# A change to a kernel

A Trainium2 kernel in raw Bass. Each change is traced through the code before it is run; then its result is given, and at the end why.

## The inputs

From the reference program:

~~~python
kernel_name = 'mk_gnn_preln_d2_gnn_r8_5acd78'
~~~

The reference program's inputs, by name, type and shape:

~~~text
x: float32 [12500, 64]
src: int32 [212500]
dst: int32 [212500]
edge_attr_16: float32 [212500, 16]
edge_type_8: int32 [212500]
L0_gnn_edge_matrix: float32 [8, 4096]
L0_gnn_w_ih: float32 [192, 64]
L0_gnn_w_hh: float32 [192, 64]
L0_gnn_b_ih: float32 [192]
L0_gnn_b_hh: float32 [192]
L1_gnn_W_att1: float32 [144, 144]
L1_gnn_b_att1: float32 [144]
L1_gnn_W_att2: float32 [1, 144]
L1_gnn_b_att2: float32 [1]
L1_gnn_W_lin: float32 [64, 64]
L1_gnn_b_lin: float32 [64]
L1_gnn_W_ih: float32 [192, 64]
L1_gnn_b_ih: float32 [192]
L1_gnn_W_hh: float32 [192, 64]
L1_gnn_b_hh: float32 [192]
~~~

## The kernel

This version passes the check below. Parts that the changes do not touch are left out, as marked.

~~~python
import concourse.bass as bass
from concourse import mybir
from contextlib import ExitStack
P = 128
N_NODES = 12500
N_EDGES = 212500
HID = 64
ATTR = 16
TYPES = 8
GATES = 3 * HID
H1 = 2 * HID + ATTR
BANK = 512
N_WIN = -(-N_NODES // P)
NW = 4 * -(-N_WIN // 4)
# ... lines 15 to 18 left out
TILES = SLOTS // P
# ... lines 20 to 23 left out
NS = 4
BODY = GV * NS
VISITS = BODY * -(-(-(-N_EDGES // P) + N_WIN - 1) // BODY)
LOOPS = VISITS // BODY
CS = 6
# ... lines 29 to 37 left out
REC0 = 2
# ... lines 39 to 43 left out
PARTS = 3
PW = PARTS * H1 // 2
# ... lines 46 to 48 left out
BIAS = BIAS0 + HID + GATES + HID
# ... lines 50 to 53 left out
EPS = 1.0e-5
# ... lines 55 to 60 left out
STREAMS = 4
HALVES = 2
R_STEP = HALVES * 4 + 1
STREAM_TILES = TILES // (STREAMS * HALVES)
RANK_LOOPS = STREAM_TILES // NS
G_LOOPS = NW // 4
G_PAIRS = 10
PAIR_LOOPS = NW // 2 // G_PAIRS
H_SLOTS = 5
# ... lines 70 to 75 stand in the diff
        self.eng, self.sem = eng, sem
        self.base = self.k = self.i = self.per = 0
    def body(self, i, per):
        if not self.per:
            self.base += self.k
        self.i, self.per, self.k = i, per, 0
    def end_body(self):
        assert self.k == self.per, (self.k, self.per)
        self.k = 0
    def end_loop(self, n):
        self.base += n * self.per
        self.i = self.per = self.k = 0
# ... lines 88 to 93 left out
    def link(self, ins):
        self.need(self.do(ins))
def first(i):
    return isinstance(i, int) and i == 0
def build(nc, x, src, dst, attr, etype, edge_matrix, w_ih0, w_hh0, b_ih0, b_hh0,
          w_att1, b_att1, w_att2, b_att2, w_lin, b_lin, w_ih1, b_ih1, w_hh1, b_hh1, out):
    f32, i32, bf16, u16 = mybir.dt.float32, mybir.dt.int32, mybir.dt.bfloat16, mybir.dt.uint16
    ALU = mybir.AluOpType
    ACT = mybir.ActivationFunctionType
    AX = mybir.AxisListType
    ENG = mybir.EngineType
    ds = bass.ds
# ... lines 106 to 108 left out
    def sem(name):
        return ctx.enter_context(nc.semaphore(name))
# ... lines 111 to 121 left out
    with ctx:
# ... lines 123 to 126 left out
        p_d = dram("src_part", [P, NW * PW])
        xs_d = dram("x_kept", [P, NW * HID])
        h_d = dram("h_kept", [P, NW * HID])
        h0T_d = dram("h0_turned", [HID, NW * P])
        hT_d = dram("h_turned", [HID, NW * P])
# ... lines 132 to 134 left out
        xs = wide[:, 0:NW * HID].rearrange("p (w k) -> p w k", k=HID)
# ... lines 136 to 147 left out
        RING = 8700
        ring = sb("ring", [P, RING])
        ident = sb("ident", [P, P])
        iota = sb("iota", [P, P])
        ones = sb("ones", [P, P])
# ... lines 153 to 155 left out
        small = sb("small", [P, 512])
        zeros = sb("zeros", [P, 3 * ATTR])
        AT = sb("AT", [P, TYPES * HID])
        wst0 = sb("wst0", [P, HID + GATES])
# ... lines 160 to 162 left out
        wab = sb("wab", [P, 2 * H1])
# ... lines 164 to 172 left out
        eps_t = sb("eps_t", [P, 1])
# ... lines 174 to 186 left out
        seed = sb("seed", [P, HALVES * STREAMS, P])
        dbc = sb("dbc", [P, P])
        unsorted = sb("unsorted", [1, 1], i32)
        before = sb("before", [P, 1], i32)
        out_of_order = sb("out_of_order", [P, 1])
        at = [0]
        def part(t, n, limit):
            at[0] += n
            assert at[0] <= limit, at[0]
            return t[:, at[0] - n:at[0]]
# ... lines 197 to 208 left out
        src_T = scan
        swin_T = part(big, COLS // 2, NW * H1).bitcast(bf16)
        q_tab = big.rearrange("p (w j) -> p w j", j=H1)
# ... lines 212 to 233 left out
        h0m = ring[:, 6780:6780 + H_SLOTS * 2 * P].rearrange("p (s u n) -> p s u n", s=H_SLOTS, u=2)
        at[0] = 0
# ... lines 236 to 244 left out
        place_T = ring[:, 5100:5100 + TILES]
        at[0] = 0
# ... lines 247 to 254 left out
        at[0] = 0
# ... lines 256 to 262 left out
        C_mp = part(ring, CS * GV * PARTS // 2, RING).bitcast(bf16).rearrange("p (s u k) -> p s u k", s=CS, u=GV)
        C_raw, C_s, C_r, C_tm, C_pen, C_mo, C_mr, C_df, C_cr, C_mg, C_z, C_d, C_p = (marks(CS) for _ in range(13))
        C_zero, C_step = part(ring, GV, RING), part(ring, GV, RING)
        C_mn = part(ring, 1 + CS * GV, RING)
        at[0] = 0
        C_V = groups(h[:, :, :].rearrange("p w k -> p (w k)"), CS, ROW, NW * HID)
# ... lines 269 to 279 stand in the diff
        G_t = pairs(2 * HID)
        G_n, G_u, G_v, G_d, G_e = (pairs(HID) for _ in range(5))
        G_c = pairs(2 * HID)
        hm = big[:, 0:NW * P].rearrange("p (w n) -> p w n", n=P)
        has = part(ring, NW, RING)
# ... lines 285 to 287 left out
        bank = [banks[:, j * BANK:(j + 1) * BANK] for j in range(8)]
# ... lines 289 to 291 left out
        def by_window(j):
            return banks[:, j * BANK:(j + 2) * BANK].rearrange("p (u n) -> p u n", u=2)
        def two(b, k):
            return b[:, 0:2 * k].rearrange("p (u k) -> p u k", u=2)
        block = ctx.enter_context(nc.Block())
        own = {e: sem(f"{e}_step") for e in ("dve", "pool")}
        turns = {e: sem(f"{e}_turns") for e in ("dve", "pool", "pe", "act")}
        w_split, w_out, w_back, at_sub = sem("w_split"), sem("w_out"), sem("w_back"), sem("at_sub")
        r_T, r_c = sem("r_T"), sem("r_c")
        a_idx, s_is, s_kl, s_seed = sem("a_idx"), sem("s_is"), sem("s_kl"), sem("s_seed")
# ... lines 302 to 308 stand in the diff
        s_flagp, s_flag = sem("s_flagp"), sem("s_flag")
        d_step, d_attr, d_ready, d_sc, d_free, d_sent, d_back, d_ids = (
            sem(f"d_{k}") for k in ("step", "attr", "ready", "sc", "free", "sent", "back", "ids"))
        t_st, t_keep, a_g = sems("t_st", 2), sems("t_keep", 2), sems("a_g", NS)
# ... lines 313 to 323 stand in the diff
        b_pad, b_padout, b_sent = sem("b_pad"), sem("b_padout"), sem("b_sent")
        c_add, c_mn, c_N, c_kl, c_S, c_St, c_STc, c_pre, c_sp, c_pt, c_pc, c_MKt, c_df, c_cr, c_mg, c_d, c_p, c_W, c_ag, c_acc = (
            sem(f"c_{k}") for k in ("add", "mn", "N", "kl", "S", "St", "STc", "pre", "sp", "pt", "pc", "MKt", "df", "cr", "mg", "d", "p", "W", "ag", "acc"))
        c_raw, c_s, c_mm = sem("c_raw"), sem("c_s"), sem("c_mm")
# ... lines 328 to 335 stand in the diff
        N_CINIT = 8
        X_LOADS = [16, 32] + [0] * (CS - 2)
        H0_LOADS = [X_LOADS[j] + (16 * (NW // 2 // H_SLOTS) if j < H_SLOTS else 0) for j in range(CS)]
        C_LOADS = [H0_LOADS[j] + 16 * GV * C_LOOPS for j in range(CS)]
        def turn(eng, name):
            eng.sem_inc(turns[name], 1)
# ... lines 342 to 381 left out
        def run_ticks(eng, tick, depth, ch=None, per=0, ns=NS, loops=LOOPS):
            def body(i, slots, alive):
                for s in slots:
                    tick(i, s, {k: ((s - k) % ns, i if s >= k else i - 1) for k in range(depth) if alive(s, k)})
            def straight(i, slots, alive):
                body(i, slots, alive)
                if ch:
                    ch.base, ch.k = ch.base + ch.k, 0
            straight(0, range(ns), lambda s, k: s >= k)
            straight(1, range(ns), lambda s, k: True)
            if ch:
                ch.base -= 2 * per
            with eng.Fori(2, loops) as i:
                if ch:
                    ch.body(i, per)
                body(i, range(ns), lambda s, k: True)
                if ch:
                    ch.end_body()
            if ch:
                ch.end_loop(loops)
            straight(loops, range(depth - 1), lambda s, k: s < k)
        def written_out(tick, depth, n):
            for k in range(n + depth - 1):
                tick(k, {d: k - d for d in range(depth) if 0 <= k - d < n})
        def loop(eng, n, body, start=0):
            if start == 0:
                body(0)
                start = 1
            with eng.Fori(start, n) as i:
                body(i)
        def after(eng, s, t, j, back=0, slots=NS, incs=1):
# ... lines 413 to 415 left out
        def after_c(eng, s, t, j, back=0, incs=1):
            after(eng, s, t, j, back, CS, incs)
        def after_g(eng, s, t, j, back=0, incs=1):
            after(eng, s, t, j, back, G_PAIRS, incs)
        def after2(eng, s, t, j, back=0, incs=1):
            after(eng, s, t, j, back, 2, incs)
        @block.sync
        def _(sp):
# ... lines 424 to 476 left out
            def load_blocks(i):
                for j in range(2):
                    if not first(i):
                        sp.wait_ge(at_T, i * 2 * PARTS)
                    sp.dma_start(A_at[:, j, :].rearrange("p (t k) -> p t k", k=ATTR),
                                 at_src[ds(i * 2 + j, 1)].rearrange("a p t k -> (a p) t k")).then_inc(at_in[j], 16)
# ... lines 483 to 511 stand in the diff
                for s in range(NS):
                    r = regs(ENG.SP, wfirst, i * NS + s, TILES - GV, 1)
                    if not first(i):
                        sp.wait_ge(b_sc[s], 16 * GV * i)
                    sp.dma_start(B_at[:, s, :, :], attrT_t[ds(r[0], GV), :, :].rearrange("t k p -> k t p")).then_inc(b_in[s], 16)
            for k in range(EARLY):
                loop(sp, 4 * (k + 1), load_attrT, 4 * k)
# ... lines 519 to 525 stand in the diff
            sp.wait_ge(b_sent, 1)
            sp.wait_ge(b_padout, 32)
            sp.dma_start(wide[:, NW * HID:N_WIN * PW], p_d[:, NW * HID:N_WIN * PW]).then_inc(p_back, 16)
            sp.wait_ge(s_vtab, 2)
            def load_rows(i):
                for s in range(CS):
                    r = regs(ENG.SP, wtile, i * C_BODY + s * GV, TILES - 1)
                    after_c(sp, c_W, s, i, CS)
                    for u in range(GV):
                        sp.dma_start(C_V[:, s, u, :], tile_of(rows_t, r[u])).then_inc(c_in[s], 16)
            loop(sp, C_LOOPS, load_rows)
            n_w = 2 * G_PAIRS
            def back(c):
                sp.dma_start(hm[0:HID, c * n_w:(c + 1) * n_w, :].rearrange("p w n -> p (w n)"), hT_d[:, c * n_w * P:(c + 1) * n_w * P]).then_inc(c_in[c], 16)
                sp.dma_start(wide[:, c * n_w * HID:(c + 1) * n_w * HID], xs_d[:, c * n_w * HID:(c + 1) * n_w * HID]).then_inc(c_in[c], 16)
            def h_back(c):
                sp.dma_start(h[:, c * n_w:(c + 1) * n_w, :].rearrange("p w k -> p (w k)"), h_d[:, c * n_w * HID:(c + 1) * n_w * HID]).then_inc(c_in[c], 16)
# ... lines 543 to 548 left out
            for c in range(2, PAIR_LOOPS):
                back(c)
# ... lines 551 to 557 stand in the diff
            sp.wait_ge(s_final, 16 * (PAIR_LOOPS + 1))
        @block.gpsimd
        def _(pool):
# ... lines 561 to 563 left out
            g.memset(ones[:, :], 1.0).then_inc(s_const, 1)
            ch.link(g.memset(ident[:, :], 0.0))
            g.memset(eps_t[:, :], EPS).then_inc(s_const, 1)
# ... lines 567 to 599 left out
            def gather(i):
                for b in range(KEPT // GV):
# ... lines 602 to 607 left out
                    turn(pool, "pool")
                    for u in range(GV):
                        g.indirect_dma_start(
# ... lines 611 to 623 stand in the diff
                    after(pool, b_row, s, i, incs=2)
                    after(pool, b_pos, s, i, incs=2)
                    turn(pool, "pool")
# ... lines 627 to 692 left out
        def _(act):
# ... lines 694 to 703 left out
            for j, (_, n, _, outs) in enumerate(turned):
                for (lo, hi), to in outs:
                    a.copy(to, bank[j // 4][lo:hi, (j % 4) * P:(j % 4) * P + n]).then_inc(s_wcopied, 1)
# ... lines 707 to 713 stand in the diff
                for m in range(0, BLOCKS, 4):
                    c = min(4, BLOCKS - m)
                    last = a.copy(to[:, m:m + c, :], four(bank[4 + m // 4], P)[:, 0:c])
                last.then_inc(r_c, 1)
            std(1, slice(0, FIRST_W))
# ... lines 719 to 742 left out
            def pick(i, k=None):
                for s in range(NS):
# ... lines 745 to 749 left out
                    if k is not None and s < PARTS:
                        for j in range(2):
                            act.wait_ge(at_T, k * 2 * PARTS + 2 * s + j + 1)
                            if not first(k):
                                act.wait_ge(at_st[j * PARTS + s], 16 * k)
                            a.copy(A_atT[:, j, s, :], bank[6 + j][:, 0:P]).then_inc(at_cp, 1)
                        c = [n for n, pair in enumerate(PAIRS) if pair[0] == s]
                        for j in range(2):
                            act.wait_ge(at_cp, k * 2 * PARTS + 2 * s + j + 1)
                            act.dma_start(at_dst[ds(k * 2 + j, 1), :, c[0]:c[-1] + 1, :].rearrange("b q c p -> (b q) c p"),
                                          A_atT[:, j, s, :].unsqueeze(1).to_broadcast([P, len(c), P])).then_inc(at_st[j * PARTS + s], 16)
            pick(0)
            pick(1, 0)
# ... lines 763 to 801 stand in the diff
                    after(act, b_DT, s, i)
                    after(act, b_hr, s, i, NS)
                    a.copy(B_DT[:, s, :, :], four(bank_b[s % 2], P)).then_inc(b_DTc, 1)
# ... lines 805 to 815 left out
            def tick(i, s, stages):
# ... lines 817 to 835 left out
                if 0 in stages:
                    after_c(act, c_St, s, i)
                    after_c(act, c_mm, s, i, CS)
                    a.activation(C_STb[:, s, :, :], four(bank_b[0], P), ACT.Identity, bias=ones[:, 0:1], scale=-1.0).then_inc(c_STc, 1)
                if 2 in stages:
# ... lines 841 to 843 left out
                    a.copy(C_PT[0:PARTS * GV, t % 2, :], bank_b[1][0:PARTS * GV, 0:P]).then_inc(c_pc, 1)
            run_ticks(act, tick, 5, None, 0, CS, C_LOOPS)
# ... lines 846 to 862 stand in the diff
            mm = nc.tensor.matmul
            tr = nc.tensor.transpose
            pe.wait_ge(s_const, N_CONST)
            pe.wait_ge(s_w, 16 * N_WDMA)
            for j, (t, n, end, _) in enumerate(turned):
                tr(bank[j // 4][0:end, (j % 4) * P:(j % 4) * P + n], t, ident[0:n, 0:n]).then_inc(s_wT, 1)
            pe.wait_ge(s_wcopied, WCOPIES)
            mm(bank[5][:, 0:GATES], raw_lin, whh1T[:, :], start=True, stop=True).then_inc(s_fold, 1)
            pe.wait_ge(s_h, 1)
# ... lines 872 to 969 left out
            def rest(i, s):
# ... lines 971 to 1002 left out
            with pe.Fori(COUNT_LOOPS, COUNT_LOOPS + RANK_LOOPS) as i:
                sums0(i, True, True)
            with pe.Fori(COUNT_LOOPS + RANK_LOOPS, TILE_LOOPS) as i:
                sums0(i, True)
            with pe.Fori(TILE_LOOPS, LOOPS) as i:
# ... lines 1008 to 1053 stand in the diff
                    after(pe, b_D, s, i)
                    after(pe, b_DTc, s, i, 2)
                    for u in range(GV):
                        last = tr(bank_b[s % 2][:, u * P:(u + 1) * P], B_D[:, s, u, :], ident_b[:, :])
# ... lines 1058 to 1130 left out
            run_ticks(pe, tick, 6, None, 0, CS, C_LOOPS)
            pe.wait_ge(n_ones, 1)
            def update1(k, stages):
# ... lines 1134 to 1156 stand in the diff
            v = nc.vector
            ch = Chain(dve, own["dve"])
# ... lines 1159 to 1161 left out
            v.memset(xs[:, N_WIN - 1:NW, :], 0.0).then_inc(s_padded, 1)
            v.memset(before[:, :], 0).then_inc(s_padded, 1)
            v.memset(raw_lin, 0.0).then_inc(s_padded, 1)
            v.memset(wab[HID:P, :], 0.0).then_inc(s_padded, 1)
            v.memset(AT[HID:P, :], 0.0).then_inc(s_padded, 1)
            v.memset(t_hT[HID:P, :, :, :], 0.0).then_inc(s_padded, 1)
            v.memset(wst0[0:HID, 0:HID], 0.0).then_inc(s_padded, 1)
            v.memset(wst0[HID:P, GATES:BIAS0], 0.0).then_inc(s_padded, 1)
# ... lines 1170 to 1192 stand in the diff
            dve.wait_ge(c_in[1], X_LOADS[1])
            normalise(2, slice(FIRST_W, NW))
            def count(c, ids, out, w):
                c.link(v.tensor_scalar(out, ids, iota[:, ds(w, 1)], None, ALU.is_equal, ALU.add, accum_out=cnt[:, ds(w, 1)]))
# ... lines 1197 to 1221 left out
            total = brow[:, 0:BIAS]
# ... lines 1223 to 1449 left out
            def candidate(j, t, gates, sT, sV):
                after_g(dve, sT, t, j)
                ch.link(v.scalar_tensor_tensor(G_u[:, t % 2, :, :], G_t[:, t % 2, :, 0:HID], 1.0, gates[:, :, GATES:4 * HID], ALU.add, ALU.mult))
                v.scalar_tensor_tensor(G_v[:, t % 2, :, :], G_u[:, t % 2, :, :], 0.5, gates[:, :, 0:HID], ALU.mult, ALU.add).then_inc(sV, 1)
            def mix(j, t, hid, sN):
                after_g(dve, sN, t, j)
# ... lines 1456 to 1494 stand in the diff
                for s in range(NS):
                    r = regs(ENG.DVE, wtile, i * BODY + s * GV, TILES - 1)
                    kl = kl_all[:, ds(i * BODY + s * GV, GV)]
                    after(dve, b_DT, s, i, NS)
                    v.tensor_tensor(B_D[:, s, :, :], iota_b[:, :].unsqueeze(1).to_broadcast([P, GV, P]),
# ... lines 1500 to 1505 left out
                    ch.link(v.scalar_tensor_tensor(B_sh[:, s, :], B_rec[:, s, :, 1], -BIG, B_in[:, s, :], ALU.add, ALU.mult))
                    if not first(i):
                        dve.wait_ge(b_sc[s], 16 * GV * i)
                    v.tensor_copy(B_row[:, s, :, ROW_SRC], B_rec[:, s, :, 0]).then_inc(b_pos, 1)
                    v.tensor_scalar(B_pos[:, s, :], B_sh[:, s, :], BIG, None, ALU.add).then_inc(b_pos, 1)
# ... lines 1511 to 1517 stand in the diff
            visit_table(1)
            v.memset(acc[:, :, :], 0.0).then_inc(c_init, 1)
            v.memset(sel, 0.0).then_inc(c_init, 1)
            dve.wait_ge(c_init, 2)
            v.tensor_copy(sel[0:PARTS * GV, :].rearrange("p (u n) -> p u n", u=GV),
                          sel_a[:, :].unsqueeze(2).to_broadcast([PARTS * GV, GV, P])).then_inc(c_init, 1)
            v.memset(C_PT, 0.0).then_inc(c_init, 1)
            v.memset(wbase_all[:, 0:1], -float(P)).then_inc(c_init, 1)
# ... lines 1526 to 1599 left out
            ch.link(v.tensor_scalar(tmp_w, has, -1.0, 1.0, ALU.mult, ALU.add))
            ch.link(v.tensor_tensor(tmp_w, tmp_w, acc[:, :, HID], ALU.add))
            ch.link(v.memset(G_c[:, :, :, 0:HID], 0.0))
            v.reciprocal(rden, tmp_w).then_inc(n_ones, 1)
            dve.wait_ge(n_ones, 1)
# ... lines 1605 to 1624 stand in the diff
        'L1_gnn_W_lin', 'L1_gnn_b_lin', 'L1_gnn_W_ih', 'L1_gnn_b_ih', 'L1_gnn_W_hh', 'L1_gnn_b_hh']
_OUTS = [((12500, 64), 'float32')]
# ... lines 1627 to 1643 left out
~~~

## The check

Each version is built for the chip and then run in the instruction-level simulator with its race detector on. The run must end, and the outputs must be finite and agree with the reference within bounds. A version can fail by a data race, a semaphore race, a deadlock, NaN or inf, wrong values, a read of memory that it has not written, or a refusal by the build. The simulator fills memory that was never written with NaN and refuses most reads of bytes that still belong to an earlier tile.

## Change 1, to the kernel above

~~~diff
--- before.py
+++ after.py
@@ -70,6 +70,13 @@
 FIRST_W = 20
 T_PAIRS = NW // 2
 AT_SQRT, AT_FLAG, AT_COUNTS, AT_SORT, AT_TURN, AT_BOUND = 7, 13, 16, 19, (22, 24), (27, 30, 32)
+G_GROUP = 5
+N_GROUPS = NW // 2 // G_GROUP
+G_NORM = (G_GROUP + 1, G_GROUP + 2, G_GROUP + 3, G_GROUP + 4)
+G_LAG = 2 * G_GROUP + 1
+G_SLOTS = NW // 2 + G_LAG + 2
+G_STORE = G_LAG + 5
+RSQRT_BITS = 0x5f3759df
 ROWS_A = 16 * ((P - 1) // 16)
 class Chain:
     def __init__(self, eng, sem):
@@ -269,11 +276,12 @@
         spare = acc_flat
         at[0] = 0
         recs1 = part(spare, TILES * 2, NW * HID).rearrange("p (t k) -> p t k", k=2)
-        P_in = part(spare, 4 * HID, NW * HID).rearrange("p (s u k) -> p s u k", s=2, u=2)
-        P_hT = part(spare, 4 * P, NW * HID).rearrange("p (s u k) -> p s u k", s=2, u=2)
-        at[0] = 0
-        P_out = part(ring, 4 * PW, RING).bitcast(bf16).rearrange("p (s u a k) -> p s u a k", s=2, u=2, a=PARTS)
-        P_rest = part(ring, 4 * H1, RING).rearrange("p (s u k) -> p s u k", s=2, u=2)
+        P_hT = [t.rearrange("p (u k) -> p u k", u=2) for t in
+                (AT[:, 0:2 * P], AT[:, 2 * P:4 * P], ring[:, 1792:1792 + 2 * P], ring[:, 1792 + 2 * P:1792 + 4 * P])]
+        P_out = seed[:, :, :].rearrange("p j n -> p (j n)")[:, 0:4 * PW].bitcast(bf16).rearrange("p (s u a k) -> p s u a k", s=2, u=2, a=PARTS)
+        P_raw = ring[:, 2304:2304 + 4 * H1].rearrange("p (s u k) -> p s u k", s=2, u=2)
+        P_rest = ring[:, 8190:8190 + 2 * H1].rearrange("p (u k) -> p u k", u=2)
+        G_sq = ring[:, 3072:3072 + 4 * G_GROUP * HID].rearrange("p (b w k) -> p b w k", b=2, k=HID)
         at[0] = 0
         def pairs(n):
             return part(ring, 4 * n, RING).rearrange("p (s u n) -> p s u n", s=2, u=2)
@@ -302,7 +310,7 @@
         r_H, r_mm, r_pos = sem("r_H"), sem("r_mm"), sem("r_pos")
         s_const, s_padded, s_ids, s_w, s_attr = (sem(f"s_{k}") for k in ("const", "padded", "ids", "w", "attr"))
         s_wT, s_wcopied = sem("s_wT"), sem("s_wcopied")
-        s_var, s_std, s_h = sem("s_var"), sem("s_std"), sem("s_h")
+        s_var, s_std, s_h, s_sq = sem("s_var"), sem("s_std"), sem("s_h"), sem("s_sq")
         s_kA = sem("s_kA")
         s_iotav = sem("s_iotav")
         s_cnt, s_tot, s_cc, s_vsums, s_vcols, s_vtab = (sem(f"s_{k}") for k in ("cnt", "tot", "cc", "vsums", "vcols", "vtab"))
@@ -313,11 +321,11 @@
         b_in, b_sc, c_in = sems("b_in", NS), sems("b_sc", NS), sems("c_in", CS)
         at_in, at_st = sems("at_in", 2), sems("at_st", 2 * PARTS)
         at_T, at_cp, s_constb = sem("at_T"), sem("at_cp"), sem("s_constb")
-        p_h, p_ones, p_T, p_Tc, p_mm, p_q, p_p, p_back = (sem(f"p_{k}") for k in ("h", "ones", "T", "Tc", "mm", "q", "p", "back"))
+        p_ones, p_raw, p_T, p_Tc, p_mm, p_q, p_p, p_back = (sem(f"p_{k}") for k in ("ones", "raw", "T", "Tc", "mm", "q", "p", "back"))
         p_st = sems("p_st", 2)
         t_T, t_Tc, t_mm, t_cp = (sem(f"t_{k}") for k in ("T", "Tc", "mm", "cp"))
         s_bd, s_bp = sem("s_bd"), sem("s_bp")
-        n_in, s_fold = sem("g1_in"), sem("s_fold")
+        n_in, s_fold, s_dev = sem("g1_in"), sem("s_fold"), sem("s_dev")
         a_D, a_mm = sem("a_D"), sem("a_mm")
         a_acc, a_zero, a_done = sem("a_acc"), sem("a_zero"), sem("a_done")
         b_D, b_pos, b_DT, b_DTc, b_hr, b_row = (sem(f"b_{k}") for k in ("D", "pos", "DT", "DTc", "hr", "row"))
@@ -328,8 +336,7 @@
         kept = sem("kept")
         c_init, c_new, c_pen = sem("c_init"), sem("c_new"), sem("c_pen")
         g_T, g_Tc, g_mm, g_t, g_v, g_n, g_x = (sem(f"g0_{k}") for k in ("T", "Tc", "mm", "t", "v", "n", "x"))
-        n_c, n_T, n_Tc, n_mm, n_t, n_v, n_n, n_x = (
-            sem(f"g1_{k}") for k in ("c", "T", "Tc", "mm", "t", "v", "n", "x"))
+        n_c = sem("g1_c")
         n_ones, s_final = sem("n_ones"), sem("s_final")
         N_CONST = 8
         N_CONSTB = 11
@@ -483,29 +490,32 @@
             loop(sp, AT_LOOPS, load_blocks)
             for b in range(2):
                 sp.wait_ge(t_keep[b], 32 * (T_PAIRS // 2))
-            def load_h0T(i):
-                for t in range(G_PAIRS):
-                    if not (first(i) and t < H_SLOTS):
-                        sp.wait_ge(g_mm, i * G_PAIRS + t - H_SLOTS + 1)
-                    sp.dma_start(h0m[0:HID, t % H_SLOTS, :, :].rearrange("p u n -> p (u n)"),
-                                 h0T_d[:, ds((i * G_PAIRS + t) * 2 * P, 2 * P)]).then_inc(c_in[t % H_SLOTS], 16)
-            loop(sp, PAIR_LOOPS, load_h0T)
-            def store_p(i):
-                for s in range(2):
-                    after2(sp, p_p, s, i)
-                    sp.dma_start(p_d[:, ds((i * 2 + s) * 2 * PW, 2 * PW)],
-                                 P_out[:, s, :, :, :].rearrange("p u a k -> p (u a k)").bitcast(f32)).then_inc(p_st[s], 16)
-                    sp.dma_start(hT_d[:, ds((i * 2 + s) * 2 * P, 2 * P)],
-                                 P_hT[0:HID, s, :, :].rearrange("p u k -> p (u k)")).then_inc(p_st[s], 16)
-            sp.wait_ge(g_x, 2 * G_LOOPS)
+            for k in range(NW // 2 + G_STORE):
+                if k < NW // 2:
+                    if k >= H_SLOTS:
+                        sp.wait_ge(g_mm, k - H_SLOTS + 1)
+                    sp.dma_start(h0m[0:HID, k % H_SLOTS, :, :].rearrange("p u n -> p (u n)"),
+                                 h0T_d[:, k * 2 * P:(k + 1) * 2 * P]).then_inc(c_in[k % H_SLOTS], 16)
+                j = k - G_LAG - 3
+                if 0 <= j < NW // 2:
+                    sp.wait_ge(p_Tc, j + 1)
+                    sp.dma_start(hT_d[:, j * 2 * P:(j + 1) * 2 * P],
+                                 P_hT[j % 4][0:HID, :, :].rearrange("p u k -> p (u k)")).then_inc(t_keep[j % 2], 16)
+                j = k - G_STORE
+                if j >= 0:
+                    sp.wait_ge(p_p, j + 1)
+                    sp.dma_start(p_d[:, j * 2 * PW:(j + 1) * 2 * PW],
+                                 P_out[:, j % 2, :, :, :].rearrange("p u a k -> p (u a k)").bitcast(f32)).then_inc(p_st[j % 2], 16)
+            for b in range(2):
+                sp.wait_ge(t_keep[b], 16 * (T_PAIRS + G_LOOPS))
+            sp.wait_ge(g_x, NW // 2)
             sp.dma_start(xs_d[:, :], wide[:, 0:NW * HID]).then_inc(kept, 16)
-            sp.wait_ge(s_h, 3)
+            sp.wait_ge(s_h, 2 + N_GROUPS)
             sp.dma_start(h_d[:, :], h[:, :, :].rearrange("p w k -> p (w k)")).then_inc(kept, 16)
             sp.wait_ge(b_pad, 3)
             sp.dma_start(rows_d[N_EDGES:N_EDGES + 3 * P, :].rearrange("(p a) k -> p (a k)", a=3),
                          padrows.rearrange("p a k -> p (a k)")).then_inc(b_padout, 16)
             sp.dma_start(rows_d[N_EDGES + 3 * P:SLOTS, :], padrows[0:N_PAD - 3 * P, 0, :]).then_inc(b_padout, 16)
-            loop(sp, G_LOOPS, store_p)
             for stored in at_st:
                 sp.wait_ge(stored, 16 * AT_LOOPS)
             def load_attrT(i):
@@ -519,7 +529,7 @@
                 if k == 0:
                     sp.wait_ge(kept, 32)
                     for s in range(2):
-                        sp.wait_ge(p_st[s], 32 * G_LOOPS)
+                        sp.wait_ge(p_st[s], 16 * G_LOOPS)
                 c = slice(k * NW * HID // EARLY, (k + 1) * NW * HID // EARLY)
                 sp.dma_start(wide[:, c], p_d[:, c]).then_inc(p_back, 16)
             loop(sp, LOOPS, load_attrT, 4 * EARLY)
@@ -551,7 +561,7 @@
                 h_back(c)
             x_out = out[0:whole, :].rearrange("(w p) f -> p w f", p=P)
             for c in range(PAIR_LOOPS):
-                sp.wait_ge(n_x, (c + 1) * G_PAIRS)
+                sp.wait_ge(g_x, NW // 2 + (c + 1) * G_PAIRS)
                 k = slice(c * n_w, min((c + 1) * n_w, N_WIN - 1))
                 sp.dma_start(x_out[:, k, :], xs[:, k, :]).then_inc(s_final, 16)
             sp.dma_start(out[whole:N_NODES, :], xs[0:LAST_NODES, N_WIN - 1, :]).then_inc(s_final, 16)
@@ -611,13 +621,6 @@
                             out=A_g[:, b * GV + u, :], out_offset=None, in_=table[:, :],
                             in_offset=bass.IndirectOffsetOnAxis(ap=A_idx[:, s, u:u + 1], axis=0)).then_inc(a_g[s], 16)
             loop(pool, TILES // KEPT, gather)
-            pool.wait_ge(s_h, 3)
-            def copy_h2(i):
-                for s in range(2):
-                    after2(pool, p_T, s, i, 2)
-                    turn(pool, "pool")
-                    g.tensor_copy(P_in[:, s, :, :], h[:, ds(i * 4 + s * 2, 2), :]).then_inc(p_h, 1)
-            loop(pool, G_LOOPS, copy_h2)
             pool.wait_ge(b_padout, 32)
             def send(i):
                 for s in range(NS):
@@ -707,7 +710,7 @@
             act.wait_ge(s_const, N_CONST)
             def std(k, w):
                 act.wait_ge(s_var, k)
-                a.activation(small[:, NW + w.start:NW + w.stop], small[:, w], ACT.Sqrt, bias=eps_t[:, :]).then_inc(s_std, 1)
+                a.activation(small[:, NW + w.start:NW + w.stop], small[:, w], ACT.Sqrt, bias=eps_t[:, :], scale=1.0 / HID).then_inc(s_std, 1)
             def copy_plane(k):
                 to = (src_T, idx_all)[k].rearrange("q (p j) -> q j p", j=BLOCKS)
                 act.wait_ge(r_T, k + 1)
@@ -763,39 +766,47 @@
             with act.Fori(2, AT_LOOPS) as i:
                 pick(i, i - 1)
             pick(None, AT_LOOPS - 1)
-            def update0(i, s, stages):
-                if 0 in stages:
-                    after_g(act, g_T, s, i)
-                    after_g(act, g_mm, s, i, H_SLOTS)
-                    a.copy(h0m[HID:P, s % H_SLOTS, :, :], two(bank[s % 2], P)[HID:P]).then_inc(g_Tc, 1)
-                if 2 in stages:
-                    t, j = stages[2]
-                    after_g(act, g_v, t, j)
-                    a.activation(G_n[:, t % 2, :, :], G_v[:, t % 2, :, :], ACT.Tanh).then_inc(g_n, 1)
-                if 1 in stages:
-                    t, j = stages[1]
-                    after_g(act, g_mm, t, j)
-                    after_g(act, g_x, t, j, 2)
-                    a.activation(G_t[:, t % 2, :, :], two(bank[2 + t % 2], 4 * HID)[:, :, HID:GATES], ACT.Tanh, scale=0.5).then_inc(g_t, 1)
-            run_ticks(act, update0, 3, None, 0, G_PAIRS, PAIR_LOOPS)
-            act.wait_ge(s_var, 3)
-            a.activation(small[:, NW:2 * NW], small[:, 0:NW], ACT.Sqrt, bias=eps_t[:, :]).then_inc(s_std, 1)
-            act.wait_ge(p_ones, 1)
-            act.wait_ge(r_pos, R_STEP * RANK_LOOPS)
-            a.copy(recs1[:, :, 0], src_T).then_inc(r_c, 1)
-            a.copy(recs1[:, :, 1], place_T).then_inc(r_c, 1)
-            act.wait_ge(r_c, 2 * REC0)
-            def tables1(i):
-                for s in range(2):
-                    after2(act, p_T, s, i)
-                    after2(act, p_mm, s, i, 2)
-                    if not first(i):
-                        act.wait_ge(p_st[s], 32 * i)
-                    a.copy(P_hT[0:HID, s, :, :], two(bank[s], P)[0:HID]).then_inc(p_Tc, 1)
-                for s in range(2):
-                    after2(act, p_mm, s, i)
-                    a.copy(q_tab[:, ds(i * 4 + s * 2, 2), :], two(bank[4 + s], H1)).then_inc(p_q, 1)
-            loop(act, G_LOOPS, tables1)
+            T = NW // 2
+            for k in range(G_SLOTS):
+                if k < T:
+                    act.wait_ge(g_T, k + 1)
+                    if k >= H_SLOTS:
+                        act.wait_ge(g_mm, k - H_SLOTS + 1)
+                    a.copy(h0m[HID:P, k % H_SLOTS, :, :], two(bank[k % 2], P)[HID:P]).then_inc(g_Tc, 1)
+                if 2 <= k < T + 2:
+                    act.wait_ge(g_v, k - 1)
+                    a.activation(G_n[:, k % 2, :, :], G_v[:, k % 2, :, :], ACT.Tanh).then_inc(g_n, 1)
+                if 1 <= k < T + 1:
+                    j = k - 1
+                    act.wait_ge(g_mm, j + 1)
+                    if j >= 2:
+                        act.wait_ge(g_x, j - 1)
+                    a.activation(G_t[:, j % 2, :, :], two(bank[2 + j % 2], 4 * HID)[:, :, HID:GATES], ACT.Tanh, scale=0.5).then_inc(g_t, 1)
+                if k == T + 1:
+                    act.wait_ge(r_pos, R_STEP * RANK_LOOPS)
+                    a.copy(recs1[:, :, 0], src_T).then_inc(r_c, 1)
+                    a.copy(recs1[:, :, 1], place_T).then_inc(r_c, 1)
+                    act.wait_ge(r_c, 2 * REC0)
+                g, step = divmod(k - G_NORM[1], G_GROUP)
+                if 0 <= g < N_GROUPS and step == 0:
+                    act.wait_ge(s_dev, g + 1)
+                    if g >= 2:
+                        act.wait_ge(s_var, 2 + g - 1)
+                    a.activation(G_sq[:, g % 2, :, :], h[:, 2 * g * G_GROUP:2 * (g + 1) * G_GROUP, :], ACT.Square).then_inc(s_sq, 1)
+                j = k - G_LAG
+                if 0 <= j < T:
+                    act.wait_ge(p_T, j + 1)
+                    if j >= 4:
+                        act.wait_ge(p_mm, j - 3)
+                        act.wait_ge(t_keep[j % 2], 16 * (T_PAIRS + (j - 4) // 2 + 1))
+                    a.copy(P_hT[j % 4][0:HID, :, :], two(bank[4], P)[0:HID]).then_inc(p_Tc, 1)
+                j = k - G_LAG - 1
+                if 0 <= j < T:
+                    act.wait_ge(p_mm, j + 1)
+                    if j >= 2:
+                        act.wait_ge(p_p, j - 1)
+                    a.copy(q_tab[:, 2 * j:2 * j + 2, :], by_window(5)[:, :, H1:2 * H1]).then_inc(p_q, 1)
+                    a.copy(P_raw[:, j % 2, :, :], by_window(5)[:, :, 0:H1]).then_inc(p_raw, 1)
             act.wait_ge(b_pad, 3)
             def rows(i, s, stages):
                 if 0 in stages:
@@ -846,17 +857,17 @@
             act.wait_ge(n_ones, 1)
             def update1(i, s, stages):
                 if 0 in stages:
-                    after_g(act, n_T, s, i)
-                    a.copy(hm[HID:P, ds((i * G_PAIRS + s) * 2, 2), :], two(bank[s % 2], P)[HID:P]).then_inc(n_Tc, 1)
+                    after_g(act, g_T, s, i + PAIR_LOOPS)
+                    a.copy(hm[HID:P, ds((i * G_PAIRS + s) * 2, 2), :], two(bank[s % 2], P)[HID:P]).then_inc(g_Tc, 1)
                 if 2 in stages:
                     t, j = stages[2]
-                    after_g(act, n_v, t, j)
-                    a.activation(G_n[:, t % 2, :, :], G_v[:, t % 2, :, :], ACT.Tanh).then_inc(n_n, 1)
+                    after_g(act, g_v, t, j + PAIR_LOOPS)
+                    a.activation(G_n[:, t % 2, :, :], G_v[:, t % 2, :, :], ACT.Tanh).then_inc(g_n, 1)
                 if 1 in stages:
                     t, j = stages[1]
-                    after_g(act, n_mm, t, j)
-                    after_g(act, n_x, t, j, 2)
-                    a.activation(G_t[:, t % 2, :, :], by_window(2 + 2 * (t % 2))[:, :, HID:GATES], ACT.Tanh, scale=0.5).then_inc(n_t, 1)
+                    after_g(act, g_mm, t, j + PAIR_LOOPS)
+                    after_g(act, g_x, t, j + PAIR_LOOPS, 2)
+                    a.activation(G_t[:, t % 2, :, :], by_window(2 + 2 * (t % 2))[:, :, HID:GATES], ACT.Tanh, scale=0.5).then_inc(g_t, 1)
             run_ticks(act, update1, 3, None, 0, G_PAIRS, PAIR_LOOPS)
         @block.tensor
         def _(pe):
@@ -1008,46 +1019,45 @@
                 sums0(i)
             pe.wait_ge(a_done, 1)
             pe.wait_ge(w_back, 16 * (1 + PARTS))
-            def update0(k, stages):
-                if 0 in stages:
+            T = NW // 2
+            pe.wait_ge(p_ones, 4)
+            for k in range(G_SLOTS):
+                if k < T:
                     if k >= 2:
                         pe.wait_ge(g_Tc, k - 1)
                     for u in range(2):
                         w = (2 * k + u) * (HID + 1)
                         last = tr(bank[k % 2][:, u * P:(u + 1) * P], acc_mem[:, w:w + 2 * HID], ident[:, :])
                     last.then_inc(g_T, 1)
-                if 1 in stages:
-                    k = stages[1]
-                    pe.wait_ge(g_Tc, k + 1)
-                    pe.wait_ge(c_in[k % H_SLOTS], X_LOADS[k % H_SLOTS] + 16 * (k // H_SLOTS + 1))
-                    if k >= 2:
-                        pe.wait_ge(g_x, k - 1)
+                j = k - 1
+                if 0 <= j < T:
+                    pe.wait_ge(g_Tc, j + 1)
+                    pe.wait_ge(c_in[j % H_SLOTS], X_LOADS[j % H_SLOTS] + 16 * (j // H_SLOTS + 1))
+                    if j >= 2:
+                        pe.wait_ge(g_x, j - 1)
                     for u in range(2):
-                        b = bank[2 + k % 2][:, u * 4 * HID:(u + 1) * 4 * HID]
+                        b = bank[2 + j % 2][:, u * 4 * HID:(u + 1) * 4 * HID]
                         mm(b, ones_b[:, :], bias3[:, 0:BIAS0], start=True, stop=False)
-                        last = mm(b, h0m[:, k % H_SLOTS, u, :], wst0[:, :], start=False, stop=True)
+                        last = mm(b, h0m[:, j % H_SLOTS, u, :], wst0[:, :], start=False, stop=True)
                     last.then_inc(g_mm, 1)
-            written_out(update0, 2, NW // 2)
-            pe.wait_ge(p_ones, 1)
-            def tables1(i):
-                for s in range(2):
-                    after2(pe, p_Tc, s, i, 2)
-                    after2(pe, p_h, s, i)
-                    turn(pe, "pe")
+                j = k - G_LAG
+                if 0 <= j < T:
+                    pe.wait_ge(s_h, 2 + j // G_GROUP + 1)
+                    if j >= 1:
+                        pe.wait_ge(p_Tc, j)
                     for u in range(2):
-                        last = tr(bank[s][0:HID, u * P:(u + 1) * P], P_in[:, s, u, :], ident[:, :])
+                        last = tr(bank[4][0:HID, u * P:(u + 1) * P], h[:, 2 * j + u, :], ident[:, :])
                     last.then_inc(p_T, 1)
-                for s in range(2):
-                    after2(pe, p_Tc, s, i)
-                    after2(pe, p_q, s, i, 2)
-                    after2(pe, p_p, s, i, 2)
+                j = k - G_LAG - 1
+                if 0 <= j < T:
+                    pe.wait_ge(p_Tc, j + 1)
+                    if j >= 1:
+                        pe.wait_ge(p_raw, j)
                     for u in range(2):
-                        mm(bank[2 + s][:, u * H1:(u + 1) * H1], P_hT[:, s, u, :], wab[:, 0:H1], start=True, stop=True)
-                        last = mm(bank[4 + s][:, u * H1:(u + 1) * H1], P_hT[:, s, u, :], wab[:, H1:2 * H1], start=True, stop=True)
+                        last = mm(bank[5 + u][:, 0:2 * H1], P_hT[j % 4][:, u, :], wab[:, :], start=True, stop=True)
                     last.then_inc(p_mm, 1)
-            loop(pe, G_LOOPS, tables1)
-            pe.wait_ge(p_q, 2 * G_LOOPS)
-            pe.wait_ge(p_p, 2 * G_LOOPS)
+            pe.wait_ge(p_q, NW // 2)
+            pe.wait_ge(p_p, NW // 2)
             pe.wait_ge(w_back, 16 * (1 + PARTS))
             def rows(i, s, stages):
                 if 0 in stages:
@@ -1134,23 +1144,23 @@
                 if 0 in stages:
                     pe.wait_ge(n_c, k + 1)
                     if k >= 2:
-                        pe.wait_ge(n_Tc, k - 1)
+                        pe.wait_ge(g_Tc, NW // 2 + k - 1)
                     for u in range(2):
                         last = tr(bank[k % 2][:, u * P:(u + 1) * P], G_c[:, k % 2, u, :], ident[:, :])
-                    last.then_inc(n_T, 1)
+                    last.then_inc(g_T, 1)
                 if 1 in stages:
                     k = stages[1]
                     if k % G_PAIRS == 0:
                         c = k // G_PAIRS
                         pe.wait_ge(c_in[c], C_LOADS[c] + 48)
-                    pe.wait_ge(n_Tc, k + 1)
+                    pe.wait_ge(g_Tc, NW // 2 + k + 1)
                     if k >= 2:
-                        pe.wait_ge(n_x, k - 1)
+                        pe.wait_ge(g_x, NW // 2 + k - 1)
                     for u in range(2):
                         b = bank[2 + 2 * (k % 2) + u]
                         mm(b[:, 0:BIAS - BIAS0], ones_b[:, :], bias3[:, BIAS0:BIAS], start=True, stop=False)
                         last = mm(b[:, 0:BIAS - BIAS0], hm[:, 2 * k + u, :], wst1[:, :], start=False, stop=True)
-                    last.then_inc(n_mm, 1)
+                    last.then_inc(g_mm, 1)
             written_out(update1, 2, NW // 2)
         @block.vector
         def _(dve):
@@ -1170,23 +1180,24 @@
             v.memset(wst1[0:HID, GATES:BIAS0 + HID], 0.0).then_inc(s_padded, 1)
             v.memset(wst1[HID:P, 0:HID], 0.0).then_inc(s_padded, 1)
             v.memset(bias3[:, :], 0.0).then_inc(s_padded, 1)
+            def per_row(t, n):
+                return t.unsqueeze(2).to_broadcast([P, n, HID])
+            def deviations(w, total, n):
+                ch.link(v.scalar_tensor_tensor(h[:, w, :], per_row(total, n), -1.0 / HID, xs[:, w, :], ALU.mult, ALU.add))
+            def scaled(w, std, n):
+                ch.link(v.reciprocal(std, std))
+                v.scalar_tensor_tensor(h[:, w, :], h[:, w, :], 0.0, per_row(std, n), ALU.max, ALU.mult).then_inc(s_h, 1)
             def normalise(k, w):
                 n = w.stop - w.start
                 flat = slice(w.start * HID, w.stop * HID)
                 sq = acc_flat[:, flat].rearrange("p (w k) -> p w k", k=HID)
                 var, std, mean = (small[:, j * NW + w.start:j * NW + w.stop] for j in range(3))
-                def bc(t):
-                    return t.unsqueeze(2).to_broadcast([P, n, HID])
                 ch.link(v.tensor_reduce(mean, xs[:, w, :], AX.X, ALU.add))
-                ch.link(v.tensor_scalar(mean, mean, 1.0 / HID, None, ALU.mult))
-                ch.link(v.tensor_tensor(h[:, w, :], xs[:, w, :], bc(mean), ALU.subtract))
+                deviations(w, mean, n)
                 ch.link(v.tensor_tensor(sq, h[:, w, :], h[:, w, :], ALU.mult))
-                ch.link(v.tensor_reduce(var, sq, AX.X, ALU.add))
-                v.tensor_scalar(var, var, 1.0 / HID, None, ALU.mult).then_inc(s_var, 1)
+                v.tensor_reduce(var, sq, AX.X, ALU.add).then_inc(s_var, 1)
                 dve.wait_ge(s_std, k)
-                ch.link(v.reciprocal(std, std))
-                ch.link(v.tensor_tensor(h[:, w, :], h[:, w, :], bc(std), ALU.mult))
-                v.tensor_scalar(h[:, w, :], h[:, w, :], 0.0, None, ALU.max).then_inc(s_h, 1)
+                scaled(w, std, n)
             dve.wait_ge(c_in[0], X_LOADS[0])
             normalise(1, slice(0, FIRST_W))
             dve.wait_ge(s_padded, N_PADDED)
@@ -1456,39 +1467,67 @@
                 ch.link(v.tensor_tensor(G_d[:, t % 2, :, :], hid, G_n[:, t % 2, :, :], ALU.subtract))
                 ch.link(v.scalar_tensor_tensor(G_e[:, t % 2, :, :], G_t[:, t % 2, :, HID:2 * HID], 1.0, G_d[:, t % 2, :, :], ALU.add, ALU.mult))
                 ch.link(v.scalar_tensor_tensor(G_d[:, t % 2, :, :], G_e[:, t % 2, :, :], 0.5, G_n[:, t % 2, :, :], ALU.mult, ALU.add))
-            def update0(i, s, stages):
-                if 1 in stages:
-                    t, j = stages[1]
-                    w = ds((j * G_PAIRS + t) * 2, 2)
-                    mix(j, t, h[:, w, :], g_n)
-                    v.tensor_tensor(xs[:, w, :], xs[:, w, :], G_d[:, t % 2, :, :], ALU.add).then_inc(g_x, 1)
-                if 0 in stages:
-                    candidate(i, s, two(bank[2 + s % 2], 4 * HID), g_t, g_v)
-            run_ticks(dve, update0, 2, ch, G_PAIRS * 4, G_PAIRS, PAIR_LOOPS)
-            dve.wait_ge(g_x, 2 * G_LOOPS)
-            normalise(3, slice(0, NW))
-            dve.wait_ge(s_h, 3)
-            ch.link(v.memset(P_hT[HID:P, :, :, :], 0.0))
-            v.memset(P_hT[HID:HID + 1, :, :, :], 1.0).then_inc(p_ones, 1)
+            for t in P_hT[2:4]:
+                ch.link(v.memset(t[HID:P, :, :], 0.0))
+            for t in P_hT:
+                v.memset(t[HID:HID + 1, :, :], 1.0).then_inc(p_ones, 1)
+            def norm_group(g, step):
+                n = 2 * G_GROUP
+                w = slice(g * n, (g + 1) * n)
+                var, std, total = (small[:, j * NW + w.start:j * NW + w.stop] for j in range(3))
+                if step == 0:
+                    ch.link(v.tensor_reduce(total, xs[:, w, :], AX.X, ALU.add))
+                    v.scalar_tensor_tensor(h[:, w, :], per_row(total, n), -1.0 / HID, xs[:, w, :], ALU.mult, ALU.add).then_inc(s_dev, 1)
+                if step == 2:
+                    dve.wait_ge(s_sq, g + 1)
+                    v.tensor_reduce(var, G_sq[:, g % 2, :, :], AX.X, ALU.add).then_inc(s_var, 1)
+                    dve.wait_ge(s_var, 2 + g + 1)
+                    ch.link(v.tensor_scalar(var, var, 1.0 / HID, EPS, ALU.mult, ALU.add))
+                    ch.link(v.tensor_scalar(std.bitcast(i32), var.bitcast(i32), 1, None, ALU.arith_shift_right))
+                    ch.link(v.tensor_scalar(std.bitcast(i32), std.bitcast(i32), -1.0, float(RSQRT_BITS), ALU.mult, ALU.add))
+                    for turn_no in range(3):
+                        ch.link(v.scalar_tensor_tensor(total, std, -0.5, var, ALU.mult, ALU.mult))
+                        ch.link(v.tensor_tensor(total, total, std, ALU.mult))
+                        m = v.scalar_tensor_tensor(std, total, 1.5, std, ALU.add, ALU.mult)
+                        if turn_no < 2:
+                            ch.link(m)
+                    m.then_inc(s_std, 1)
+                if step == 3:
+                    dve.wait_ge(s_std, 2 + g + 1)
+                    v.scalar_tensor_tensor(h[:, w, :], h[:, w, :], 0.0, per_row(std, n), ALU.max, ALU.mult).then_inc(s_h, 1)
+            T = NW // 2
+            for k in range(G_SLOTS):
+                if 1 <= k < T + 1:
+                    j = k - 1
+                    w = slice(2 * j, 2 * j + 2)
+                    mix(j // G_PAIRS, j % G_PAIRS, h[:, w, :], g_n)
+                    v.tensor_tensor(xs[:, w, :], xs[:, w, :], G_d[:, j % 2, :, :], ALU.add).then_inc(g_x, 1)
+                if k < T:
+                    candidate(k // G_PAIRS, k % G_PAIRS, two(bank[2 + k % 2], 4 * HID), g_t, g_v)
+                for step, lag in enumerate(G_NORM):
+                    g, rest = divmod(k - lag, G_GROUP)
+                    if 0 <= g < N_GROUPS and rest == 0:
+                        if step == 0:
+                            dve.wait_ge(g_x, (g + 1) * G_GROUP)
+                        norm_group(g, step)
+                j = k - G_LAG - 2
+                if 0 <= j < T:
+                    t = j % 2
+                    po = [P_out[:, t, :, i, :] for i in range(PARTS)]
+                    dve.wait_ge(p_raw, j + 1)
+                    if j >= 1:
+                        dve.wait_ge(p_p, j)
+                    if j >= 2:
+                        dve.wait_ge(p_st[t], 16 * (j // 2))
+                    ch.link(v.tensor_copy(po[0], P_raw[:, t, :, :]))
+                    ch.link(v.tensor_tensor(P_rest, P_raw[:, t, :, :], po[0], ALU.subtract))
+                    ch.link(v.tensor_copy(po[1], P_rest))
+                    v.tensor_tensor(po[2], P_rest, po[1], ALU.subtract).then_inc(p_p, 1)
             dve.wait_ge(r_c, 2 * REC0)
             v.memset(B_row[:, :, :, ROW_ONE:ROW], 1.0).then_inc(b_pad, 1)
             v.memset(padrows, 0.0).then_inc(b_pad, 1)
             dve.wait_ge(b_pad, 2)
             v.memset(padrows[:, :, ROW_SRC], float(PAD_KEY)).then_inc(b_pad, 1)
-            def tables1(i):
-                ch.body(i, 2 * 3)
-                for s in range(2):
-                    after2(dve, p_mm, s, i)
-                    if not first(i):
-                        dve.wait_ge(p_st[s], 32 * i)
-                    po = [P_out[:, s, :, k, :] for k in range(PARTS)]
-                    ch.link(v.tensor_copy(po[0], two(bank[2 + s], H1)))
-                    ch.link(v.tensor_tensor(P_rest[:, s, :, :], two(bank[2 + s], H1), po[0], ALU.subtract))
-                    ch.link(v.tensor_copy(po[1], P_rest[:, s, :, :]))
-                    v.tensor_tensor(po[2], P_rest[:, s, :, :], po[1], ALU.subtract).then_inc(p_p, 1)
-                ch.end_body()
-            loop(dve, G_LOOPS, tables1)
-            ch.end_loop(G_LOOPS)
             dve.wait_ge(s_constb, N_CONSTB)
             def rows(i):
                 ch.body(i, (3 + GV) * NS)
@@ -1511,7 +1550,7 @@
                 ch.end_body()
             dve.wait_ge(b_pad, 3)
             for s in range(2):
-                dve.wait_ge(p_st[s], 32 * G_LOOPS)
+                dve.wait_ge(p_st[s], 16 * G_LOOPS)
             loop(dve, LOOPS, rows)
             ch.end_loop(LOOPS)
             dve.wait_ge(b_sent, 1)
@@ -1605,20 +1644,20 @@
             def update1(i, s, stages):
                 if 0 in stages:
                     w = ds((i * G_PAIRS + s) * 2, 2)
-                    after_g(dve, n_T, s, i, 2)
+                    after_g(dve, g_T, s, i + PAIR_LOOPS, 2)
                     v.tensor_tensor(G_c[:, s % 2, :, HID:], acc[:, w, 0:HID], rden[:, w].unsqueeze(2).to_broadcast([P, 2, HID]),
                                     ALU.mult).then_inc(n_c, 1)
                 if 3 in stages:
                     t, j = stages[3]
                     w = ds((j * G_PAIRS + t) * 2, 2)
-                    mix(j, t, by_window(2 + 2 * (t % 2))[:, :, 4 * HID:5 * HID], n_n)
+                    mix(j + PAIR_LOOPS, t, by_window(2 + 2 * (t % 2))[:, :, 4 * HID:5 * HID], g_n)
                     after_g(dve, n_in, t, j)
                     ch.link(v.tensor_tensor(G_e[:, t % 2, :, :], G_d[:, t % 2, :, :], h[:, w, :], ALU.subtract))
                     ch.link(v.tensor_tensor(G_d[:, t % 2, :, :], G_e[:, t % 2, :, :], has[:, w].unsqueeze(2).to_broadcast([P, 2, HID]), ALU.mult))
-                    v.tensor_tensor(xs[:, w, :], xs[:, w, :], G_d[:, t % 2, :, :], ALU.add).then_inc(n_x, 1)
+                    v.tensor_tensor(xs[:, w, :], xs[:, w, :], G_d[:, t % 2, :, :], ALU.add).then_inc(g_x, 1)
                 if 2 in stages:
                     t, j = stages[2]
-                    candidate(j, t, by_window(2 + 2 * (t % 2)), n_t, n_v)
+                    candidate(j + PAIR_LOOPS, t, by_window(2 + 2 * (t % 2)), g_t, g_v)
             run_ticks(dve, update1, 4, ch, G_PAIRS * 6, G_PAIRS, PAIR_LOOPS)
 _INS = ['x', 'src', 'dst', 'edge_attr_16', 'edge_type_8', 'L0_gnn_edge_matrix', 'L0_gnn_w_ih', 'L0_gnn_w_hh',
         'L0_gnn_b_ih', 'L0_gnn_b_hh', 'L1_gnn_W_att1', 'L1_gnn_b_att1', 'L1_gnn_W_att2', 'L1_gnn_b_att2',
~~~

### Trace

1. Hunks in order.
- Constants: NW = 100, so T = 50, N_GROUPS = 10, G_NORM = (6,7,8,9), G_LAG = 11, G_SLOTS = 63, G_STORE = 16.
- Buffers: P_hT gets four slots (two in AT, two in ring 1792..2304). P_out moves to seed, P_raw is ring 2304..2880, G_sq ring 3072..4352, P_rest ring 8190..8478.
- Semaphores: s_sq, p_raw, s_dev are new; p_h and most n_* go, and layer 1 continues on g_*.
- SP: one unrolled loop loads h0T, stores hT_d on `t_keep[j % 2]` and stores p_d on `p_st[j % 2]`.
- Pool: copy_h2 goes.
- ACT: update0, Square, the recs1 copies and the table copies share one loop; std gains scale 1/HID.
- PE: tables use banks 4, 5, 6 inside the update0 loop.
- DVE: grouped normalisation with a bit-trick rsqrt, and table splitting.
- Layer 1: thresholds shift by 50.

2. Sizes. G_t takes 512 columns and five HID pairs 1280, reaching 1792, so P_hT[2:4] lies exactly on G_c, which layer 0 does not use. P_raw needs 4*144 = 576. G_sq needs 4*5*64 = 1280 and ends at 4352, below place_T at 5100. h0m spans 6780..8060. P_rest ends at 8478 < 8700. P_out needs 4*216 = 864 of seed's 1024. The named users stay apart; other ring parts are left out.

3. PSUM. `bank[4][0:HID, ...]` takes 256 columns and `bank[5 + u][:, 0:2 * H1]` takes 288, each within 512. PE rewrites bank 4 after `pe.wait_ge(p_Tc, j)`. It rewrites banks 5 and 6 after p_raw j, which ACT raises after both of its copies, the q copy being earlier on a FIFO engine. Banks 0 to 3 keep the g_Tc and g_x waits. No bank conflict appears here.

4. Could the slots deadlock? DVE slot k's candidate waits for g_t, needing ACT and PE slot k+1. Group 0: mix of pairs 0..4 ends at slot 5; step 0 at slot 6 waits g_x 5. ACT squares at slot 7, after its G_t Tanh in that slot; DVE step 2 runs at slot 8 and step 3 at slot 9, raising s_h to 3. PE first needs s_h 3 at slot 11, while DVE slot 9 needs only PE slot 10. Middle: g = 5 gives s_h 8 at slot 34 and PE needs it at slot 36. Last: g = 9 gives s_h 12 at slot 54 and PE needs it at 56. Final table splitting is j = 49 at slot 62. SP iteration 14 stores hT pair 0, needing ACT slot 11; ACT first wants that store at slot 15. No cycle.

5. Arithmetic. var*1/64 + EPS is shifted, negated and added to 0x5f3759df. The fp32 ALU rounds the integer, which only perturbs the seed. Three turns compute std*(1.5 - 0.5*var*std*std). `ALU.max, ALU.mult` then gives relu(h) times a positive inverse deviation. In `scaled`, Sqrt with scale 1/HID on the raw sum replaces the dropped multiply. Equivalent.

6. Norm ordering. s_var stands at 2 after the first normalisations, so `2 + g + 1` is DVE's own new increment. G_sq reuse by group g waits s_var g+1, meaning group g-2 has been reduced. s_std passes from ACT to DVE only after DVE has waited for ACT's second increment. Closed.

7. P_out. DVE at j = 2 waits `p_st[t], 16 * (j // 2)` = 16, the store of j = 0. Can the store of j = 2 already feed p_st[0]? It waits for p_p 3, which DVE raises only after this wait. One store per semaphore is outstanding at the wait, so this reuse is exact.

8. P_hT by the same test. Slot is j % 4, but the semaphore is `t_keep[j % 2]`, so slots 0 and 2 share t_keep[0]. Base: 16*50 = 800 per semaphore, confirmed by SP's `32 * (T_PAIRS // 2)` = 800 wait. ACT at j = 4 waits `16 * (T_PAIRS + (j - 4) // 2 + 1)` = 816 before overwriting slot 0. Store 0 brings 16. Store 2 is issued by SP after `sp.wait_ge(p_Tc, j + 1)` = 3, and ACT raises p_Tc to 3 at j = 2, which has no t_keep wait because of `if j >= 4`.

9. Does anything finish store 0 before store 2 starts? SP between them waits g_mm 11 and 12, and p_Tc 2 and 3; none concerns a store. ACT's `act.wait_ge(p_mm, j - 3)` shows PE is done with slot 0, not the DMA. So both stores can be in flight on t_keep[0] when ACT waits for 816. The Trainium skill's DMA page states that completion is not FIFO per issuing engine, and that two DMAs in flight on one semaphore let engine increments of the later fill the count of the earlier. Hence 816 can be met with store 2's increments while store 0 still reads AT.

10. Does it clear later? At j = 6 ACT waits 832 for stores 0 and 2. Store 4 needs p_Tc 5, raised by ACT at j = 4, before the wait at j = 6, so store 4 may add to the same count. The odd semaphore repeats this with j = 1, 3, 5. Last trip j = 49 waits 16*(50+22+1) = 1168 for stores through 45, with store 47 possibly out. The ambiguity is on every trip.

11. Order of recs1 against q_tab. Formerly `a.copy(recs1[:, :, 0], src_T)` and its r_c wait preceded every q_tab write. Now the q copies start at slot 12 and recs1 is copied at slot 51. q_tab covers big; whether scan lies in big is on left-out lines, so this stays open. recs1 over acc_flat is safe on the PE side, since ACT has waited g_T 50 at slot 49.

12. Layer 1. g_T, g_Tc, g_mm, g_t, g_v, g_n, g_x each end layer 0 at 50, and every layer-1 wait adds 50 or PAIR_LOOPS*10 = 50. p_ones reaches 4 before PE starts. The G_c zero columns are rewritten before n_ones. Removing copy_h2 drops Pool's s_h wait; Pool's next step waits b_padout.

13. Weighing. The firm finding on printed lines is the reuse of four P_hT slots under two DMA semaphores: an intermediate threshold that two outstanding stores can meet. Its consequence would be a write under a reading DMA, but the ambiguous wait comes first. The src_T order is a second, unprovable risk. A checker that treats one queue's stores as ordered would miss the first. The forecast is a semaphore race on t_keep.

Verdict before the run: it fails with a semaphore race (chance of passing: 38 in 100).

### Result

The version failed with a semaphore race.

~~~text
SemaphoreRace: Activation (I-5246) waits for semaphore $150 t_keep0 >= 816, which can be met by SP (I-590) (incremented it to 816) and also by SP (I-598) (incremented it to 832): on hardware the wait may pass after either.
~~~

## Trying a fix

Steps 8 and 9 found it: Activation's 816 on t_keep0 means store 0, but SP's I-598, store 2, shares that semaphore. Each P_hT slot needs its own count. The DVE's reduced p_st wait also dropped the turned stores, so that cover is restored.

~~~diff
--- before.py
+++ after.py
@@ -324,4 +324,5 @@
         p_ones, p_raw, p_T, p_Tc, p_mm, p_q, p_p, p_back = (sem(f"p_{k}") for k in ("ones", "raw", "T", "Tc", "mm", "q", "p", "back"))
         p_st = sems("p_st", 2)
+        p_hst = sems("p_hst", 4)
         t_T, t_Tc, t_mm, t_cp = (sem(f"t_{k}") for k in ("T", "Tc", "mm", "cp"))
         s_bd, s_bp = sem("s_bd"), sem("s_bp")
@@ -501,5 +502,5 @@
                     sp.wait_ge(p_Tc, j + 1)
                     sp.dma_start(hT_d[:, j * 2 * P:(j + 1) * 2 * P],
-                                 P_hT[j % 4][0:HID, :, :].rearrange("p u k -> p (u k)")).then_inc(t_keep[j % 2], 16)
+                                 P_hT[j % 4][0:HID, :, :].rearrange("p u k -> p (u k)")).then_inc(p_hst[j % 4], 16)
                 j = k - G_STORE
                 if j >= 0:
@@ -507,6 +508,6 @@
                     sp.dma_start(p_d[:, j * 2 * PW:(j + 1) * 2 * PW],
                                  P_out[:, j % 2, :, :, :].rearrange("p u a k -> p (u a k)").bitcast(f32)).then_inc(p_st[j % 2], 16)
-            for b in range(2):
-                sp.wait_ge(t_keep[b], 16 * (T_PAIRS + G_LOOPS))
+            for b in range(4):
+                sp.wait_ge(p_hst[b], 16 * ((NW // 2 + 3 - b) // 4))
             sp.wait_ge(g_x, NW // 2)
             sp.dma_start(xs_d[:, :], wide[:, 0:NW * HID]).then_inc(kept, 16)
@@ -799,5 +800,5 @@
                     if j >= 4:
                         act.wait_ge(p_mm, j - 3)
-                        act.wait_ge(t_keep[j % 2], 16 * (T_PAIRS + (j - 4) // 2 + 1))
+                        act.wait_ge(p_hst[j % 4], 16 * (j // 4))
                     a.copy(P_hT[j % 4][0:HID, :, :], two(bank[4], P)[0:HID]).then_inc(p_Tc, 1)
                 j = k - G_LAG - 1
@@ -1525,4 +1526,6 @@
                     v.tensor_tensor(po[2], P_rest, po[1], ALU.subtract).then_inc(p_p, 1)
             dve.wait_ge(r_c, 2 * REC0)
+            for b in range(4):
+                dve.wait_ge(p_hst[b], 16 * ((NW // 2 + 3 - b) // 4))
             v.memset(B_row[:, :, :, ROW_ONE:ROW], 1.0).then_inc(b_pad, 1)
             v.memset(padrows, 0.0).then_inc(b_pad, 1)
~~~

Store j waits for p_Tc j+1, raised only after the slot's previous store is counted, so each trip is exact. Final counts are 13, 13, 12 and 12 stores. The change removed eight semaphores and added three, so four more fit. The DVE wait precedes b_pad, which ACT needs, and no turned store needs b_pad. The chief remaining risk is q_tab over src_T, likely harmless but resting on a left-out line. Chance of passing: 77 in 100.

The patched version passed the check.

The run confirms that one semaphore per P_hT slot removes the race, and the four slots keep their overlap; no chip run was made. The patch cures the reported fault. The DVE wait was not tested alone: that the turned stores' buffers are reused there is a guess at left-out lines. "Restored" is loose in one respect: the old p_st wait stood just before the rows loop, and this one comes earlier, before b_pad.

## Why change 1 failed

The deciding rule is the check's: a wait must not be meetable by an increment that is ordered neither after the wait nor after the increments it counted. On a chip ACT could overwrite slot 0 while its store still reads it (not run). Before the change the hT_d stores were counted on p_st, with one semaphore per slot, and ACT waited `p_st[s], 32 * i` before each refill.

The trace in hindsight. The forecast was right, and steps 8 and 9 decided it. Step 10's "The ambiguity is on every trip" is too wide: j = 0 to 3 have no t_keep wait, and the printed message shows the ambiguity only at the first wait, j = 4. Step 5 puts the Sqrt in `scaled`; it is in ACT's `std`, and `scaled` takes only the reciprocal, the max and the product. Step 11 rested on left-out lines, whether scan lies in big. The patched version leaves the order of recs1 and q_tab as it was, and its simulator run raised no fault there; the printed lines still do not show the layout.

To carry over. When a change deepens a buffer ring fed to DMA stores, check how many stores can be in flight on each semaphore: a wait that does not count the next store on its semaphore is sound if that store is issued after the wait has passed, or after the stores that the wait counts have completed. One semaphore per slot gives the first here; an issuing engine that waits for the earlier store before it issues the next would give the second.
